# A change to a kernel

A Trainium2 kernel in raw Bass. Each change is traced through the code before it is run; then its result is given, and at the end why.

## The inputs

From the reference program:

~~~python
kernel_name = 'mk_gnn_resnorm_d1_gnn_r8_773865'
_drawn_inputs = setup_inputs
def setup_inputs(seed: int=0):
    np.random.seed(seed)
    _w = jnp.asarray
    def _rec_inputs():
        import jax
        import jax.numpy as jnp
        _gk = jax.random.key(seed)
        x = -0.0003713 + 1 * jax.random.normal(jax.random.fold_in(_gk, 1), (12500, 256), jnp.float32)
        src = jax.random.randint(jax.random.fold_in(_gk, 2), (200000,), 0, 12500, jnp.int32)
        dst = jax.random.randint(jax.random.fold_in(_gk, 3), (200000,), 0, 12500, jnp.int32)
        _o = jnp.argsort(dst, stable=True)
        src = src[_o]
        dst = dst[_o]
        edge_weight = jax.random.uniform(jax.random.fold_in(_gk, 12), (200000,), jnp.float32, 0.0, 0.999998)
        return (x, src, dst, edge_weight)
    x, src, dst, edge_weight = _rec_inputs()
    def _L0_gnn_setup():
        import jax, jax.numpy as jnp
        import numpy as np
        N_NODES = 6250
        N_EDGES = 100000
        IN_DIM, HID_DIM, OUT_DIM, N_HEADS = (256, 256, 64, 4)
        ATT_DIM = OUT_DIM * 2 + 1
        key = jax.random.key(seed)
        ks = jax.random.split(key, 8)
        s = 0.05
        return {'x': jax.random.normal(ks[0], (N_NODES, IN_DIM), dtype=jnp.float32), 'idx': jax.random.randint(ks[1], (2, N_EDGES), 0, N_NODES, dtype=jnp.int32), 'elem': jax.random.uniform(ks[2], (N_EDGES,), dtype=jnp.float32), 'W1': jax.random.normal(ks[3], (N_HEADS, IN_DIM, HID_DIM), dtype=jnp.float32) * s, 'b1': jnp.zeros((N_HEADS, HID_DIM), jnp.float32), 'W2': jax.random.normal(ks[4], (N_HEADS, HID_DIM, OUT_DIM), dtype=jnp.float32) * s, 'b2': jnp.zeros((N_HEADS, OUT_DIM), jnp.float32), 'A1': jax.random.normal(ks[5], (N_HEADS, ATT_DIM, ATT_DIM), dtype=jnp.float32) * s, 'ab1': jnp.zeros((N_HEADS, ATT_DIM), jnp.float32), 'A2': jax.random.normal(ks[6], (N_HEADS, ATT_DIM, 1), dtype=jnp.float32) * s, 'ab2': jnp.zeros((N_HEADS, 1), jnp.float32)}
    _L0_gnn_all = _L0_gnn_setup()
    _L0_gnn_in = {k: v for k, v in _L0_gnn_all.items() if k in ('W1', 'b1', 'W2', 'b2', 'A1', 'ab1', 'A2', 'ab2')}
    del _L0_gnn_all
    return {'x': x, 'src': src, 'dst': dst, 'edge_weight': edge_weight, 'L0_gnn_W1': _L0_gnn_in['W1'], 'L0_gnn_b1': _L0_gnn_in['b1'], 'L0_gnn_W2': _L0_gnn_in['W2'], 'L0_gnn_b2': _L0_gnn_in['b2'], 'L0_gnn_A1': _L0_gnn_in['A1'], 'L0_gnn_ab1': _L0_gnn_in['ab1'], 'L0_gnn_A2': _L0_gnn_in['A2'], 'L0_gnn_ab2': _L0_gnn_in['ab2']}
def setup_inputs(seed=0):
    import zlib
    import numpy as np
    out = dict(_drawn_inputs(seed))
    spreads = {'L0_gnn_b1': (0.0, 0.1),
     'L0_gnn_b2': (0.0, 0.1),
     'L0_gnn_ab1': (0.0, 0.8),
     'L0_gnn_ab2': (0.0, 2.0)}
    factors = {'edge_weight': 8.0, 'L0_gnn_A1': 8.0, 'L0_gnn_A2': 8.0}
    for name, (base, spread) in spreads.items():
        noise = np.random.default_rng([zlib.crc32(name.encode()), seed]).standard_normal(out[name].shape)
        drawn = base * np.exp(spread * noise) if base else spread * noise
        out[name] = jnp.asarray(drawn.astype(out[name].dtype))
    for name, factor in factors.items():
        out[name] = (out[name] * factor).astype(out[name].dtype)
    return out
~~~

## The kernel

This version passes the check below. Parts that the changes do not touch are left out, as marked.

~~~python
from contextlib import ExitStack
import concourse.bass as bass
from concourse import mybir
ALU = mybir.AluOpType
ACT = mybir.ActivationFunctionType
F32 = mybir.dt.float32
I32 = mybir.dt.int32
BF16 = mybir.dt.bfloat16
AX_X = mybir.AxisListType.X
def gnn_layer(nc, x, src, dst, weight, W1, b1, W2, b2, A1, ab1, A2, ab2, out):
    N, D = x.shape
    E = src.shape[0]
    H, _, HID = W1.shape
    DO = W2.shape[2]
    AT = 2 * DO + 1
    P = 128
    WN = 125
    W = N // WN
    GROUPS = W // 4
    EP = 125
    EC = E // EP
# ... lines 22 to 24 left out
    CH = 4
    CHUNKS = LOT // CH
    assert N == WN * W and E == EP * EC and CPI * GROUPS == EC and CHUNKS * CH * SUBS == CPI
    ZW = H * AT
# ... lines 29 to 41 stand in the diff
    HI, LO = 16, 8
# ... lines 43 to 49 stand in the diff
    p_table = nc.dram_tensor("p_table", (N, 3 * ZW), BF16, kind="Internal").ap()
    records = nc.dram_tensor("records", (P * NT, 4), F32, kind="Internal").ap()
    shift_rows = nc.dram_tensor("shift_rows", (NSB, H), F32, kind="Internal").ap()
    ctx = ExitStack()
    with ctx:
        def sb(name, shape, dt=F32):
            return ctx.enter_context(nc.sbuf_tensor(name, shape, dt))
        def sem(name):
# ... lines 58 to 64 stand in the diff
        ones_b = sb("ones_b", [P, P], BF16)
        before = sb("before", [P, P], BF16)
        iota_row = sb("iota_row", [P, WN])
        iota_win = sb("iota_win", [P, CH, W], BF16)
# ... lines 69 to 75 stand in the diff
        e_val = sb("e_val", [P, RING, H])
        tile_max = sb("tile_max", [P, SPB, H])
        head_max = sb("head_max", [H, SPB])
        max_diag = sb("max_diag", [H, SPB, H])
        shift = sb("shift", [P, SPB, H])
        e_sh = sb("e_sh", [P, RING, H])
        drop = sb("drop", [P, SPB, H])
        decay = sb("decay", [P, SPB, H])
# ... lines 84 to 93 stand in the diff
            used[0] += n
            return acc[:, used[0] - n:used[0]]
        w1_s = carve(KC * H * HID).rearrange("p (k h n) -> p k h n", k=KC, h=H)
        w2_s = carve(MC * P).rearrange("p (m n) -> p m n", m=MC)
        ad_s = carve(2 * 2 * HALF).rearrange("p (q u n) -> p q u n", q=2, u=2)
# ... lines 99 to 126 left out
        def carve_z(n):
            used_z[0] += n
            return z[:, used_z[0] - n:used_z[0]]
# ... lines 130 to 140 left out
        counts = carve_z(W)
        sizes_i = carve_z(W).bitcast(I32)
        sizes = carve_z(W)
        ends = carve_z(W)
# ... lines 145 to 158 stand in the diff
        s_edge_step = sem("s_edge_step")
        s_a_step = sem("s_a_step")
        s_a_rows = sem("s_a_rows")
# ... lines 162 to 193 left out
        s_oh = sem("s_oh")
        s_count = sem("s_count")
        s_carry = sem("s_carry")
# ... lines 197 to 212 stand in the diff
        s_e_leaky = sem("s_e_leaky")
        s_bias_mask = sem("s_bias_mask")
        s_head_max = sem("s_head_max")
# ... lines 216 to 218 left out
        s_shift_all = sem("s_shift_all")
        s_tmax = sem("s_tmax")
# ... lines 221 to 225 left out
        s_w = sem("s_w")
        s_wf = sem("s_wf")
        s_agg = sem("s_agg")
# ... lines 229 to 248 left out
        CG = 5
        CGROUPS = W // CG
        CR = 4
# ... lines 252 to 281 stand in the diff
        N_PARTS = 7
        N_TAB_STEPS = 15
        N_EMPTY = -(-NT * 4 // (SB * 4 * 16))
        N_TAB = -(-NT // 512)
        def live(i, k, off):
            return not isinstance(i, int) or 0 <= i * SPB + k + off < NSB
        def since(eng, semaphore, count):
            if not (isinstance(count, int) and count <= 0):
                eng.wait_ge(semaphore, count)
# ... lines 291 to 298 left out
        def finish_pipeline(eng, step):
            for k in range(CR):
                step(0, k)
            with eng.Fori(1, CGROUPS // CR) as i:
                for k in range(CR):
                    step(i, k)
            step(CGROUPS // CR, 0)
            step(CGROUPS // CR, 1)
        def win_at(pack, j):
# ... lines 308 to 324 stand in the diff
            sp.dma_start(weight_f[0:EP, :], weight.rearrange("(p c) -> p c", p=EP)).then_inc(s_edges, 16)
            sp.dma_start(dst_i[0:EP, :], dst.rearrange("(p c) -> p c", p=EP)).then_inc(s_edges, 16)
            for k in range(KC):
# ... lines 328 to 336 left out
            sp.dma_start(ab1_b, ab1.rearrange("(a h) n -> a (h n)", a=1).to_broadcast([P, ZW])).then_inc(s_weights, 16)
# ... lines 338 to 363 left out
            def group(g):
# ... lines 365 to 373 left out
            for slot in range(2):
                for r in range(3):
                    sp.dma_start(p_win[WN + r:WN + r + 1, slot, :], a_parts[0:1, :]).then_inc(s_a_rows, 16)
            sp.wait_ge(s_a_rows, 16 * 6)
            sp.wait_ge(s_tab_step, N_TAB_STEPS)
# ... lines 379 to 387 stand in the diff
                for v in range(2):
                    done = sp.value_load(end_prev[0:1, bass.ds(g * 2 + v, 1)], min_val=1, max_val=NT + 1)
                    sp.wait_ge(s_z_mm, done)
                    sp.dma_start(p_win[0:WN, v, :], p_w[bass.ds(g, 1), v, :, :].rearrange("a p n -> (a p) n")).then_inc(s_win[v], 16)
                    sp.wait_ge(s_win[v], g * 16 + 16)
                    sp.sem_inc(s_win_ready, 1)
            x_c = x.rearrange("(g w p) n -> g p w n", w=CG, p=WN)
            sp.wait_ge(s_acc, NT)
            sp.wait_ge(s_shift_all, NSB)
# ... lines 397 to 409 left out
        def _(pool):
# ... lines 411 to 459 left out
            def scatter(g):
                for s in range(SUBS):
                    pool.wait_ge(s_at, g * 2 * SUBS + 2 * s + 2)
                    pool.sem_inc(s_passed, 1)
                    for c in range(LOT):
                        pool.indirect_dma_start(
                            out=records, out_offset=bass.IndirectOffsetOnAxis(ap=pos_at[0:EP, s, c:c + 1], axis=0),
                            in_=rec_out[0:EP, s, 4 * c:4 * c + 4], in_offset=None, compute_op=ALU.bypass).then_inc(s_scat[s], 16)
            loop(pool, GROUPS, scatter)
            pool.wait_ge(s_start, 1)
            rec_b = rec[:, :, :].bitcast(BF16)
# ... lines 471 to 484 stand in the diff
                    pool.wait_ge(s_shift, i * SPB + (k - 1))
                    pool.sem_inc(s_passed, 1)
# ... lines 487 to 514 stand in the diff
            pool.memset(c_eps, EPS).then_inc(s_c_const, 1)
            pool.iota(c_id, [[SC, KS]], base=0, channel_multiplier=1, allow_small_or_imprecise_dtypes=True).then_inc(s_c_const, 1)
            def add_x(i, k):
                if live_c(i, k, 0):
                    g = i * CR + k
                    pool.wait_ge(s_c_y, g + 1)
                    pool.wait_ge(s_c_x[k % 2], i * (8 * CR) + (k // 2 + 1) * 16)
                    pool.sem_inc(s_passed, 1)
                    pool.tensor_tensor(c_y[0:WN, k, :, :], c_y[0:WN, k, :, :], c_x[0:WN, k % 2, :, :], ALU.add).then_inc(s_c_add, 1)
            finish_pipeline(pool, add_x)
        @block.tensor
        def _(pe):
            pe.wait_ge(s_const, 13)
            pe.matmul(psum[:, 0, 0:HCOL * LO], zeros_b, ones_b[:, 0:HCOL * LO], start=True, stop=False,
                      skip_group_check=True).then_inc(s_hist, 1)
            def count_windows(g):
                for b in range(2):
                    pe.wait_ge(s_hist_oh, g * 2 + b + 1)
                    for c in range(0, HB, HCOL):
                        mm = pe.matmul(psum[:, 0, 0:HCOL * LO], hi_oh[0:EP, b, c:c + HCOL, :].rearrange("p c n -> p (c n)"),
# ... lines 535 to 543 left out
            def prefix(g, q):
# ... lines 545 to 548 left out
                for c in range(CH):
# ... lines 550 to 552 left out
                    mm = pe.matmul(o[:, c * W:(c + 1) * W], before[0:EP, :], oh, start=False, stop=(c == CH - 1),
                                   skip_group_check=True)
                mm.then_inc(s_count, 1)
            def hidden(g, m):
# ... lines 557 to 561 left out
                for k in range(KC):
                    mm = pe.matmul(psum[:, 2 + m % 2, 0:NG], w1_s[:, k, h, c * P:(c + 1) * P], x_t[:, k, :],
                                   start=(k == 0), stop=(k == KC - 1))
                mm.then_inc(s_h_mm, 1)
            def feats(g, q):
                if q:
                    pe.wait_ge(s_f_ev, g * 2 + 1)
                for m in range(MC // 2 * q, MC // 2 * (q + 1)):
                    pe.wait_ge(s_h_ev, g * MC + m + 1)
                    mm = pe.matmul(psum[:, 4, 0:NG], w2_s[:, m, :], h_t[:, m, :], start=(m == MC // 2 * q),
                                   stop=(m == MC // 2 * (q + 1) - 1))
                mm.then_inc(s_f_mm, 1)
            def window(g, w):
# ... lines 575 to 580 left out
                for q in range(2):
                    mm = pe.matmul(psum[0:WN, 5 + q, 0:HALF], f_t[:, q, at], ad_s[:, q, 0, :], start=True, stop=True)
                mm.then_inc(s_p_mm, 1)
                since(pe, s_t_ev, n)
                for q in range(2):
                    mm = pe.transpose(psum[0:WN, 7, q * P:(q + 1) * P], f_t[:, q, at], ident[:, :])
                mm.then_inc(s_t_mm, 1)
                since(pe, s_q_ev, n)
                for q in range(2):
                    mm = pe.matmul(psum[0:WN, 2 + q, 0:HALF], f_t[:, q, at], ad_s[:, q, 1, :], start=True, stop=True)
# ... lines 591 to 595 left out
            def group(g):
# ... lines 597 to 599 left out
                for c in range(KC):
                    for w in range(4):
                        mm = pe.transpose(psum[:, [7, 4][c], w * WN:(w + 1) * WN], x_rows[0:WN, w, c * P:(c + 1) * P],
# ... lines 603 to 609 left out
            pe.wait_ge(s_carry, EC // CH + 1)
# ... lines 611 to 613 left out
            pe.matmul(psum[0:W, 1, 0:1], ends[0:1, :], ones_f[0:1, 0:1], start=True, stop=True).then_inc(s_tab_mm, 1)
            pe.wait_ge(s_base, 6)
            for n, o in enumerate(range(0, NT, 512)):
                m = min(512, NT - o)
# ... lines 618 to 657 stand in the diff
                    pe.transpose(psum[0:H, 7, 0:P], tile_max[:, (k - 1) % SPB, :], ident[:, :]).then_inc(s_tmax_t, 1)
                def max_to_all():
                    pe.wait_ge(s_diag, i * SPB + k)
# ... lines 661 to 688 stand in the diff
                mm = pe.matmul(psum[:, 0, 0:W * H], ones_f[0:SC, :], c_pick[0:SC, k, :, :].rearrange("p w h -> p (w h)"),
                               start=(k == 0), stop=(k == KS - 1))
            mm.then_inc(s_c_factor, 1)
        @block.scalar
        def _(act):
            act.wait_ge(s_weights, N_W)
            def group(g):
                act.wait_ge(s_xt_mm, g + 1)
                since(act, s_h_mm, g * MC)
                for c in range(KC):
                    act.activation(x_t[:, c, :], psum[:, [7, 4][c], 0:NG], ACT.Copy).then_inc(s_xt, 1)
# ... lines 700 to 704 left out
                for q in range(2):
                    act.wait_ge(s_f_mm, g * 2 + q + 1)
                    act.activation(f_t[:, q, :], psum[:, 4, 0:NG], ACT.Identity, bias=b2_s[:, q:q + 1]).then_inc(s_f_ev, 1)
                for w in range(4):
# ... lines 709 to 711 left out
                    act.activation(p_out[0:WN, w % 2, 0:ZW], p_f[0:WN, :], ACT.Copy).then_inc(s_p_hi, 1)
                    act.wait_ge(s_q_mm, n + 1)
                    since(act, s_qf_st[w % 2], g * 32 + w // 2 * 16)
                    act.activation(qf_out[0:WN, w % 2, 0:ZW].rearrange("p (q n) -> p q n", q=2), psum[0:WN, 2:4, 0:HALF],
                                   ACT.Copy).then_inc(s_q_ev, 1)
                    act.wait_ge(s_p_rest, n + 1)
# ... lines 718 to 729 stand in the diff
                    op.then_inc(s_wf, 1)
                def exps():
                    o, kk = (k - 1) % SPB * SB, (k - 1) % SPB
                    act.wait_ge(s_esh, i * SPB + k)
                    act.activation(z_t[:, o:o + SB, ZW:QW].rearrange("p t (h f) -> p t h f", f=HF)[:, :, :, DO],
# ... lines 735 to 755 stand in the diff
            act.wait_ge(s_c_const, 2)
            o_c = out.rearrange("(g w p) n -> g p w n", w=CG, p=WN)
            def scale(i, k):
                g = i * CR + k
                if live_c(i, k, -1):
                    b = (k - 1) % CR
                    act.wait_ge(s_c_var, g)
                    act.activation(c_sd[0:WN, b, :], c_mv[0:WN, b, :, 1], ACT.Sqrt, bias=c_eps[0:WN, :]).then_inc(s_c_std, 1)
# ... lines 764 to 775 left out
        def _(dve):
# ... lines 777 to 846 left out
            def sort_pick(g, s, q):
# ... lines 848 to 855 left out
                for c in range(CH):
                    own = count_t[0:EP, q % 2, c * W:(c + 1) * W]
                    op = dve.scalar_tensor_tensor(out=own, in0=own, scalar=1.0,
                                                  in1=win_oh[0:EP, q % 2, c, :], op0=ALU.mult, op1=ALU.mult,
                                                  accum_out=pos_f[0:EP, s, q * CH + c:q * CH + c + 1])
# ... lines 861 to 897 left out
            def group(g):
# ... lines 899 to 909 left out
            dve.tensor_copy(end_col[0:W, :], psum[0:W, 1, 0:1]).then_inc(s_base, 1)
            dve.wait_ge(s_base, 5)
            dve.tensor_scalar(win_done[0:W, :], win_iota[0:W, :], end_col[0:W, :], None, ALU.is_ge).then_inc(s_base, 1)
            for n, o in enumerate(range(0, NT, 512)):
                m = min(512, NT - o)
# ... lines 915 to 934 stand in the diff
                dve.wait_ge(s_tab_step, n + 2)
                op().then_inc(s_tab_step, 1)
            assert len(table_steps) + 2 == N_TAB_STEPS
# ... lines 938 to 953 left out
            dve.memset(acc[:, :], 0.0).then_inc(s_acc_zero, 1)
            dve.memset(shift[:, SPB - 1, :], LOW).then_inc(s_acc_zero, 1)
            dve.wait_ge(s_acc_zero, 2)
            dve.wait_ge(s_start, 1)
            rec_b = rec[:, :, :].bitcast(BF16)
            def step(i, k):
                def tile(off, j):
                    return i * RING + (k + off) * SB + j
# ... lines 962 to 970 stand in the diff
                    dve.tensor_tensor(ev, er, bias_mask[:, o:o + SB, :], ALU.add).then_inc(s_e_bias, 1)
                def leaky():
                    dve.wait_ge(s_e_bias, sbn(0))
                    dve.scalar_tensor_tensor(out=ev, in0=ev, scalar=0.2, in1=ev, op0=ALU.mult, op1=ALU.max).then_inc(s_e_leaky, 1)
                def tiles_max():
                    dve.wait_ge(s_e_leaky, sbn(0))
                    dve.tensor_reduce(tile_max[:, kk, :], ev.rearrange("p t h -> p h t"), AX_X, ALU.max).then_inc(s_tmax, 1)
                def heads_max():
                    dve.wait_ge(s_tmax_t, sbn(0))
                    dve.tensor_reduce(head_max[:, kk:kk + 1], psum[0:H, 7, 0:P], AX_X, ALU.max).then_inc(s_head_max, 1)
                def diagonal():
                    dve.wait_ge(s_head_max, sbn(0))
                    dve.tensor_scalar(max_diag[:, kk, :], ident[0:H, 0:H], head_max[:, kk:kk + 1], None, ALU.mult).then_inc(s_diag, 1)
# ... lines 984 to 990 stand in the diff
                    dve.tensor_tensor(e_sh[:, o:o + SB, :], ev,
                                      shift[:, kk, :].unsqueeze(1).to_broadcast([P, SB, H]), ALU.subtract).then_inc(s_esh, 1)
# ... lines 993 to 1036 stand in the diff
            dve.tensor_copy(c_last[:, :], last_sb[:, :]).then_inc(s_c_last, 1)
            dve.wait_ge(s_c_shifts, 32)
            dve.tensor_tensor(c_shift[0:SC], c_shift[0:SC], shift_all[0:SC, NSB - 1:NSB, :].to_broadcast([SC, KS, H]), ALU.subtract)\
               .then_inc(s_c_diff, 1)
            dve.wait_ge(s_c_last, 1)
            dve.wait_ge(s_c_const, 2)
            for k in range(KS):
                dve.tensor_scalar(c_oh[0:SC, k, :], c_last[0:SC, :], c_id[0:SC, k:k + 1], None, ALU.is_equal).then_inc(s_c_onehot, 1)
            dve.wait_ge(s_c_onehot, KS)
            dve.wait_ge(s_c_exp, 1)
            for k in range(KS):
                dve.tensor_tensor(c_pick[0:SC, k, :, :], c_oh[0:SC, k, :].unsqueeze(2).to_broadcast([SC, W, H]),
                                  c_exp[0:SC, k, :].unsqueeze(1).to_broadcast([SC, W, H]), ALU.mult).then_inc(s_c_pick, 1)
# ... lines 1050 to 1093 left out
def kernel(**inputs):
# ... lines 1095 to 1099 left out
    arrays, args = {}, []
    for name in _INS:
        a = _np.ascontiguousarray(inputs[name])
        arrays[f"in_{name}_dram"] = a
        args.append(nc.dram_tensor(f"in_{name}_dram", a.shape, _mybir.dt.from_np(a.dtype), kind="ExternalInput").ap())
    args.append(nc.dram_tensor("out_0_dram", arrays["in_x_dram"].shape, _mybir.dt.float32, kind="ExternalOutput").ap())
# ... lines 1106 to 1108 left out
~~~

## The check

Each version is built for the chip and then run in the instruction-level simulator with its race detector on. The run must end, and the outputs must be finite and agree with the reference within bounds. A version can fail by a data race, a semaphore race, a deadlock, NaN or inf, wrong values, a read of memory that it has not written, or a refusal by the build. The simulator fills memory that was never written with NaN and refuses most reads of bytes that still belong to an earlier tile.

## Change 1, to the kernel above

~~~diff
--- before.py
+++ after.py
@@ -29,13 +29,18 @@
     HF = DO + 1
     QW = ZW + H * HF
     HALF = 2 * AT
-    SB = 4
-    RING = 16
+    SB = 8
+    RING = 24
     SPB = RING // SB
     NT = (E + W * (P - 1)) // P
-    NT = -(-NT // RING) * RING
+    NT = -(-NT // SB) * SB
     NSB = NT // SB
-    BODIES = NT // RING
+    BODIES = NSB // SPB - 1
+    PEH = 1
+    NA = (H - PEH) * AT if PEH else HALF
+    NB = ZW - NA
+    ZB = 3
+    HALF_SB = SB // 2
     KC = D // P
     MC = H * HID // P
     NG = 4 * WN
@@ -43,7 +48,6 @@
     HCOL = P // HI
     HB = 32
     assert HI <= W <= HI * LO and EC % (2 * HB) == 0
-    PE_ADDS = (0, 1)
     EPS = 1e-5
     LOW = -1e30
     qf_table = nc.dram_tensor("qf_table", (N, QW), F32, kind="Internal").ap()
@@ -58,7 +62,6 @@
             return ctx.enter_context(nc.semaphore(name))
         acc = sb("acc", [P, max(W * H * HF, 25600)])
         z = sb("z", [P, RING * QW])
-        rec_all = sb("rec_all", [P, NT * 4])
         p_win = sb("p_win", [P, 2, 3 * ZW], BF16)
         ident = sb("ident", [P, P])
         ones_f = sb("ones_f", [P, P])
@@ -69,7 +72,7 @@
         a2_b = sb("a2_b", [P, ZW])
         ab2_b = sb("ab2_b", [P, H])
         onehot = sb("onehot", [P, RING, P])
-        onehot_t = sb("onehot_t", [P, RING // 2, P], BF16)
+        onehot_t = sb("onehot_t", [P, SB, P], BF16)
         rec = sb("rec", [P, RING, 4])
         bias_mask = sb("bias_mask", [P, RING, H])
         e_raw = sb("e_raw", [P, RING, H])
@@ -84,10 +87,10 @@
         shift_all = sb("shift_all", [P, NSB, H])
         last_sb = sb("last_sb", [P, W], I32)
         end_prev = sb("end_prev", [1, W], I32)
-        win_pack = sb("win_pack", [1, NSB], I32)
+        win_pack = sb("win_pack", [1, NT // 4], I32)
         psum = ctx.enter_context(nc.psum_tensor("psum", [P, 8, 512], F32))
         win_of = onehot[0:1, :, :].rearrange("p t n -> p (t n)").bitcast(I32)[:, 0:NT]
-        row_tmp = onehot_t[0:1, :, :].rearrange("p t n -> p (t n)").bitcast(I32)[:, 0:NSB]
+        row_tmp = onehot_t[0:1, :, :].rearrange("p t n -> p (t n)").bitcast(I32)[:, 0:NT // 4]
         assert NT <= RING * P
         used = [0]
         def carve(n):
@@ -145,14 +148,13 @@
         end_col = carve_z(1)
         zeros_b = carve_z(P // 2 + 1).bitcast(BF16)[:, 0:P]
         win_done = carve_z(NT // 2).bitcast(BF16)
+        weight_f = carve_z(EC)
         assert used_z[0] <= RING * QW
-        weight_f = rec_all[:, 0:EC]
         empty = p_win[:, :, :].rearrange("p a n -> p (a n)").bitcast(F32)[:, 0:SB * 4 * 16]
         p_flat = p_win[:, :, :].rearrange("p a n -> p (a n)")
         shift_flat = shift_all[:, :, :].rearrange("p s h -> p (s h)")
         z_t = z[:, :].rearrange("p (t n) -> p t n", t=RING)
         acc_w = acc[:, 0:W * H * HF].rearrange("p (w n) -> p w n", w=W)
-        rec_words = rec_all[:, :].rearrange("p (t n) -> p t n", n=4)
         s_const = sem("s_const")
         s_weights = sem("s_weights")
         s_edges = sem("s_edges")
@@ -197,16 +199,16 @@
         s_pos = sem("s_pos")
         s_at = sem("s_at")
         s_scat = [sem(f"s_scat{n}") for n in range(SUBS)]
-        s_rec_first = sem("s_rec_first")
-        s_rec_all = sem("s_rec_all")
         s_start = sem("s_start")
         s_win = [sem(f"s_win{n}") for n in range(2)]
         s_win_ready = sem("s_win_ready")
-        s_rec = sem("s_rec")
+        s_rec = [sem(f"s_rec{n}") for n in range(SPB)]
         s_onehot = sem("s_onehot")
         s_oht_mm = sem("s_oht_mm")
         s_oht = sem("s_oht")
         s_z_mm = sem("s_z_mm")
+        s_z_added = sem("s_z_added")
+        s_z_free = sem("s_z_free")
         s_gather = [sem(f"s_gather{n}") for n in range(RING)]
         s_dot = sem("s_dot")
         s_e_bias = sem("s_e_bias")
@@ -252,30 +254,33 @@
         SC = next(NSB // n for n in range(1, NSB) if NSB % n == 0 and NSB // n <= P)
         KS = NSB // SC
         assert CGROUPS * CG == W and CGROUPS % CR == 0
-        used_c = [0, 0]
-        def carve_c(n, arena):
-            used_c[arena] += n
-            return (z, rec_all)[arena][:, used_c[arena] - n:used_c[arena]]
-        c_x = carve_c(2 * CG * D, 0).rearrange("p (b w n) -> p b w n", b=2, w=CG)
-        c_y = carve_c(CR * CG * D, 0).rearrange("p (b w n) -> p b w n", b=CR, w=CG)
-        c_o = carve_c(2 * CG * D, 0).rearrange("p (b w n) -> p b w n", b=2, w=CG)
+        used_c = [0]
+        def carve_c(n):
+            used_c[0] += n
+            return z[:, used_c[0] - n:used_c[0]]
+        c_x = carve_c(2 * CG * D).rearrange("p (b w n) -> p b w n", b=2, w=CG)
+        c_y = carve_c(CR * CG * D).rearrange("p (b w n) -> p b w n", b=CR, w=CG)
+        c_o = carve_c(2 * CG * D).rearrange("p (b w n) -> p b w n", b=2, w=CG)
+        c_id = carve_c(KS)
+        c_last = carve_c(W)
+        c_shift = carve_c(KS * H).rearrange("p (k h) -> p k h", k=KS)
+        c_exp = carve_c(KS * H).rearrange("p (k h) -> p k h", k=KS)
+        c_oh = carve_c(KS * W).rearrange("p (k w) -> p k w", k=KS)
+        c_pick = carve_c(KS * W * H).rearrange("p (k w h) -> p k w h", k=KS, w=W)
+        c_s = carve_c(W * H).rearrange("p (w h) -> p w h", w=W)
+        c_d = carve_c(W * H).rearrange("p (w h) -> p w h", w=W)
+        c_k = carve_c(W * H).rearrange("p (w h) -> p w h", w=W)
+        c_st = carve_c(CR * CG * 6).rearrange("p (b w n) -> p b w n", b=CR, w=CG)
+        c_mv = carve_c(CR * CG * 2).rearrange("p (b w n) -> p b w n", b=CR, w=CG)
+        c_sd = carve_c(CR * CG).rearrange("p (b w) -> p b w", b=CR)
+        c_is = carve_c(CR * CG).rearrange("p (b w) -> p b w", b=CR)
+        c_nb = carve_c(CR * CG).rearrange("p (b w) -> p b w", b=CR)
+        c_eps = carve_c(1)
         assert used_c[0] <= RING * QW
-        c_id = carve_c(KS, 1)
-        c_last = carve_c(W, 1)
-        c_shift = carve_c(KS * H, 1).rearrange("p (k h) -> p k h", k=KS)
-        c_exp = carve_c(KS * H, 1).rearrange("p (k h) -> p k h", k=KS)
-        c_oh = carve_c(KS * W, 1).rearrange("p (k w) -> p k w", k=KS)
-        c_pick = carve_c(KS * W * H, 1).rearrange("p (k w h) -> p k w h", k=KS, w=W)
-        c_s = carve_c(W * H, 1).rearrange("p (w h) -> p w h", w=W)
-        c_d = carve_c(W * H, 1).rearrange("p (w h) -> p w h", w=W)
-        c_k = carve_c(W * H, 1).rearrange("p (w h) -> p w h", w=W)
-        c_st = carve_c(CR * CG * 6, 1).rearrange("p (b w n) -> p b w n", b=CR, w=CG)
-        c_mv = carve_c(CR * CG * 2, 1).rearrange("p (b w n) -> p b w n", b=CR, w=CG)
-        c_sd = carve_c(CR * CG, 1).rearrange("p (b w) -> p b w", b=CR)
-        c_is = carve_c(CR * CG, 1).rearrange("p (b w) -> p b w", b=CR)
-        c_nb = carve_c(CR * CG, 1).rearrange("p (b w) -> p b w", b=CR)
-        c_eps = carve_c(1, 1)
-        assert used_c[1] <= NT * 4
+        def z_one(slot):
+            return psum[:, slot % ZB, 0:NA] if PEH == 1 else psum[:, slot % ZB * 2, 0:NA]
+        def z_two(slot):
+            return psum[:, 3, slot % ZB * NB:(slot % ZB + 1) * NB] if PEH == 1 else psum[:, slot % ZB * 2 + 1, 0:NB]
         block = ctx.enter_context(nc.Block())
         N_W = 16 * (KC + MC + 2 * H + 5 + 2)
         N_EDGE = 13
@@ -308,17 +313,14 @@
             return nc.s_assert_within((pack // (1 << 7 * j)) % 128 if j else pack % 128, 0, W - 1,
                                       skip_runtime_bounds_check_because="the table is clipped at W - 1")
         def pipeline(eng, step):
-            step(-1, 2)
-            step(-1, 3)
+            step(-1, SPB - 1)
             for k in range(SPB):
                 step(0, k)
-            with eng.Fori(1, BODIES - 1) as i:
+            with eng.Fori(1, BODIES) as i:
                 for k in range(SPB):
                     step(i, k)
-            for k in range(SPB):
-                step(BODIES - 1, k)
-            step(BODIES, 0)
-            step(BODIES, 1)
+            for n in range(BODIES * SPB, NSB + 2):
+                step(n // SPB, n % SPB)
         @block.sync
         def _(sp):
             sp.dma_start(src_i[0:EP, :], src.rearrange("(p c) -> p c", p=EP)).then_inc(s_edges, 16)
@@ -379,9 +381,8 @@
             for n in range(SUBS):
                 sp.wait_ge(s_scat[n], 16 * LOT * GROUPS)
             rec_d = records.rearrange("(p t) n -> p (t n)", p=P)
-            sp.dma_start(rec_all[:, 0:RING * 4], rec_d[:, 0:RING * 4]).then_inc(s_rec_first, 16)
-            sp.dma_start(rec_all[:, RING * 4:], rec_d[:, RING * 4:]).then_inc(s_rec_all, 16)
-            sp.wait_ge(s_rec_first, 16)
+            sp.dma_start(rec[:, 0:SB, :].rearrange("p t n -> p (t n)"), rec_d[:, 0:SB * 4]).then_inc(s_rec[0], 16)
+            sp.wait_ge(s_rec[0], 16)
             sp.sem_inc(s_start, 1)
             p_w = p_table.rearrange("(g v p) n -> g v p n", v=2, p=WN)
             with sp.Fori(0, W // 2) as g:
@@ -471,14 +472,8 @@
             def step(i, k):
                 def tile(off, j):
                     return i * RING + (k + off) * SB + j
-                def take_records():
-                    o = (k + 2) % SPB * SB
-                    if isinstance(i, int) and (i, k) == (0, 2):
-                        pool.wait_ge(s_rec_all, 16)
-                    if live(i, k, -2):
-                        pool.wait_ge(s_tmax, i * SPB + k - 1)
-                    pool.tensor_copy(rec[:, o:o + SB, :], rec_words[:, bass.ds(tile(2, 0), SB), :]).then_inc(s_rec, 1)
-                    pool.wait_ge(s_rec, i * SPB + k + 3)
+                o = (k + 1) % SPB * SB
+                def bias_masks():
                     pool.tensor_tensor(bias_mask[:, o:o + SB, :], ab2_b[:, :].unsqueeze(1).to_broadcast([P, SB, H]),
                                        rec_b[:, o:o + SB, 5:6].to_broadcast([P, SB, H]), ALU.add).then_inc(s_bias_mask, 1)
                 def keep_shift():
@@ -487,28 +482,22 @@
                     pool.tensor_copy(shift_all[:, bass.ds(i * SPB + (k - 2), 1), :].rearrange("p a h -> p (a h)"),
                                      shift[:, (k - 2) % SPB, :]).then_inc(s_shift_all, 1)
                 def gather(j):
-                    slot = ((k + 1) * SB + j) % RING
                     if j == 0:
-                        pool.wait_ge(s_rec, i * SPB + k + 2)
-                    if live(i, k, -3):
-                        pool.wait_ge(s_agg, tile(-3, j) + 1)
+                        pool.wait_ge(s_rec[(k + 1) % SPB], i * 16 + ((k + 1) // SPB + 1) * 16)
+                    if live(i, k, -2):
+                        pool.wait_ge(s_agg, tile(-2, j) + 1)
                     pool.sem_inc(s_passed, 1)
                     pool.indirect_dma_start(
-                        out=z_t[:, slot, :], out_offset=None, in_=qf_table,
-                        in_offset=bass.IndirectOffsetOnAxis(ap=rec[:, slot, 3:4].bitcast(I32), axis=0),
-                        compute_op=ALU.bypass).then_inc(s_gather[slot], 16)
-                if live(i, k, 2):
-                    take_records()
-                if live(i, k, 1):
-                    gather(0)
-                if live(i, k, -2):
-                    keep_shift()
-                if live(i, k, 1):
-                    gather(1)
-                if live(i, k, 1):
-                    gather(2)
-                if live(i, k, 1):
-                    gather(3)
+                        out=z_t[:, o + j, :], out_offset=None, in_=qf_table,
+                        in_offset=bass.IndirectOffsetOnAxis(ap=rec[:, o + j, 3:4].bitcast(I32), axis=0),
+                        compute_op=ALU.bypass).then_inc(s_gather[o + j], 16)
+                for j in range(SB):
+                    if live(i, k, 1):
+                        gather(j)
+                    if j == 0 and live(i, k, 1):
+                        bias_masks()
+                    if j == 1 and live(i, k, -2):
+                        keep_shift()
             pipeline(pool, step)
             pool.wait_ge(s_acc, NT)
             pool.wait_ge(s_shift_all, NSB)
@@ -618,40 +607,36 @@
                 pe.matmul(psum[0:1, 2 + n, 0:m], ones_b[0:W, 0:1], win_done[0:W, o:o + m], start=True, stop=True).then_inc(s_tab_mm, 1)
             pe.wait_ge(s_start, 1)
             pe.sem_inc(s_z_mm, 1)
-            def z_parts(t, slot, w, lap):
-                pe.wait_ge(s_win_ready, w + 1)
-                for half in range(2):
-                    for part in range(3):
-                        mm = pe.matmul(psum[:, slot % 2 * 2 + half, 0:HALF], onehot_t[:, slot % (RING // 2), :],
-                                       p_flat[:, bass.ds((w % 2) * (3 * ZW) + (part * ZW + half * HALF), HALF)],
-                                       start=(part == 0), stop=(part == 2 and half not in PE_ADDS))
-                pe.wait_ge(s_gather[slot], lap * 16 + 16)
-                for half in PE_ADDS:
-                    mm = pe.matmul(psum[:, slot % 2 * 2 + half, 0:HALF], ident[:, :],
-                                   z_t[:, slot, half * HALF:(half + 1) * HALF], start=False, stop=True)
-                mm.then_inc(s_z_mm, 1)
             def step(i, k):
                 def tile(off, j):
                     return i * RING + (k + off) * SB + j
-                def sum_up(off, j):
-                    t, slot = tile(off, j), ((k + off) * SB + j) % RING
+                def sum_up(j):
+                    t, slot = tile(-2, j), ((k - 2) * SB + j) % RING
                     pe.wait_ge(s_wf, t + 1)
                     since(pe, s_acc, t - 1)
-                    pe.matmul(psum[:, 4 + slot % 2, 0:H * HF], onehot[:, slot, :], z_t[:, slot, ZW:QW], start=True, stop=True)\
+                    pe.matmul(psum[:, 4 + j % 2, 0:H * HF], onehot[:, slot, :], z_t[:, slot, ZW:QW], start=True, stop=True)\
                       .then_inc(s_agg, 1)
                 def hidden_src(j):
-                    slot = (k * SB + j) % RING
-                    w = win_at(pack, j)
-                    if j == 0:
-                        pe.wait_ge(s_oht, i * SPB + k + 1)
-                    since(pe, s_dot, tile(0, j) - 1)
-                    z_parts(tile(0, j), slot, w, i)
-                def turn():
-                    pe.wait_ge(s_onehot, i * SPB + k + 3)
-                    if live(i, k, 1):
-                        pe.wait_ge(s_oht, i * SPB + k + 2)
-                    for j in range(SB):
-                        mm = pe.transpose(psum[:, 6, j * P:(j + 1) * P], onehot[:, ((k + 2) * SB + j) % RING, :], ident[:, :])
+                    t, slot = tile(0, j), k * SB + j
+                    w = win_at(packs[j // 4], j % 4)
+                    if j % HALF_SB == 0:
+                        pe.wait_ge(s_oht, (i * SPB + k) * 2 + (j // HALF_SB + 1))
+                    since(pe, s_z_free, t - (ZB - 1))
+                    pe.wait_ge(s_win_ready, w + 1)
+                    for o, n, to in ((0, NA, z_one(slot)), (NA, NB, z_two(slot))):
+                        for part in range(3):
+                            mm = pe.matmul(to, onehot_t[:, j, :], p_flat[:, bass.ds((w % 2) * (3 * ZW) + (part * ZW + o), n)],
+                                           start=(part == 0), stop=(part == 2 and not (o and PEH)), skip_group_check=True)
+                    if PEH:
+                        pe.wait_ge(s_gather[slot], i * 16 + 16)
+                        mm = pe.matmul(z_two(slot), ident[:, :], z_t[:, slot, NA:ZW], start=False, stop=True, skip_group_check=True)
+                    mm.then_inc(s_z_mm, 1)
+                def turn(off, u):
+                    group = (i * SPB + (k + off)) * 2 + u
+                    pe.wait_ge(s_onehot, group + 1)
+                    since(pe, s_oht, group)
+                    for j in range(HALF_SB):
+                        mm = pe.transpose(psum[:, 6, j * P:(j + 1) * P], onehot[:, ((k + off) * SB + u * HALF_SB + j) % RING, :], ident[:, :])
                     mm.then_inc(s_oht_mm, 1)
                 def max_t():
                     pe.wait_ge(s_tmax, i * SPB + k)
@@ -661,28 +646,21 @@
                     pe.matmul(psum[:, 7, P:P + H], ones_f[0:H, :], max_diag[:, (k - 1) % SPB, :], start=True, stop=True)\
                       .then_inc(s_max_b, 1)
                 if live(i, k, 0):
-                    pack = pe.value_load(win_pack[0:1, bass.ds(i * SPB + k, 1)], min_val=0, max_val=(1 << 28) - 1)
-                    hidden_src(0)
-                if live(i, k, -2):
-                    sum_up(-2, 1)
-                if live(i, k, 0):
-                    hidden_src(1)
-                if live(i, k, -2):
-                    sum_up(-2, 2)
-                if live(i, k, -1):
-                    max_t()
-                if live(i, k, 0):
-                    hidden_src(2)
-                if live(i, k, -2):
-                    sum_up(-2, 3)
-                if live(i, k, -1):
-                    max_to_all()
-                if live(i, k, 0):
-                    hidden_src(3)
-                if live(i, k, 2):
-                    turn()
-                if live(i, k, -1):
-                    sum_up(-1, 0)
+                    packs = [pe.value_load(win_pack[0:1, bass.ds((i * SPB + k) * (SB // 4) + q, 1)], min_val=0, max_val=(1 << 28) - 1)
+                             for q in range(SB // 4)]
+                for j in range(SB):
+                    if live(i, k, 0):
+                        hidden_src(j)
+                    if j == SB // 4 and live(i, k, 0):
+                        turn(0, 1)
+                    if j == SB // 4 and live(i, k, -1):
+                        max_t()
+                    if j == SB // 2 and live(i, k, -1):
+                        max_to_all()
+                    if j == SB - SB // 4 and live(i, k, 1):
+                        turn(1, 0)
+                    if live(i, k, -2):
+                        sum_up(j)
             pipeline(pe, step)
             pe.wait_ge(s_c_pick, KS)
             for k in range(KS):
@@ -718,12 +696,14 @@
                     act.activation(p_out[0:WN, w % 2, ZW:2 * ZW], p_f[0:WN, :], ACT.Copy).then_inc(s_p_mid, 1)
             loop(act, GROUPS, group)
             act.wait_ge(s_start, 1)
+            rec_d = records.rearrange("(p t) n -> p (t n)", p=P)
             def step(i, k):
                 def tile(off, j):
                     return i * RING + (k + off) * SB + j
-                def weight(off, j):
-                    slot = ((k + off) * SB + j) % RING
-                    act.wait_ge(s_w, i * SPB + (k + off) + 1)
+                def weight(j):
+                    slot = ((k - 1) * SB + j) % RING
+                    if j == 0:
+                        act.wait_ge(s_w, i * SPB + k)
                     for h in range(H):
                         o = ZW + h * HF
                         op = act.activation(z_t[:, slot, o:o + DO], z_t[:, slot, o:o + DO], ACT.Copy, scale=z_t[:, slot, o + DO:o + HF])
@@ -735,21 +715,28 @@
                                    e_sh[:, o:o + SB, :], ACT.Exp).then_inc(s_w, 1)
                     act.wait_ge(s_drop, i * SPB + k)
                     act.activation(decay[:, kk, :], drop[:, kk, :], ACT.Exp).then_inc(s_decay, 1)
-                def take_turned():
-                    o = k % 2 * SB
-                    act.wait_ge(s_oht_mm, i * SPB + k + 3)
-                    if live(i, k, 0):
-                        act.wait_ge(s_z_mm, tile(0, SB - 1) + 2)
-                    act.activation(onehot_t[:, o:o + SB, :].rearrange("p t n -> p (t n)"), psum[:, 6, :], ACT.Copy).then_inc(s_oht, 1)
-                if live(i, k, -2):
-                    weight(-2, 2)
-                    weight(-2, 3)
-                if live(i, k, 2):
-                    take_turned()
+                def take_turned(off, u):
+                    group = (i * SPB + (k + off)) * 2 + u
+                    act.wait_ge(s_oht_mm, group + 1)
+                    if live(i, k, off - 1):
+                        act.wait_ge(s_z_mm, tile(off - 1, u * HALF_SB + HALF_SB - 1) + 2)
+                    act.activation(onehot_t[:, u * HALF_SB:(u + 1) * HALF_SB, :].rearrange("p t n -> p (t n)"),
+                                   psum[:, 6, 0:HALF_SB * P], ACT.Copy).then_inc(s_oht, 1)
+                def load_records():
+                    kn = (k + 2) % SPB
+                    act.dma_start(rec[:, kn * SB:(kn + 1) * SB, :].rearrange("p t n -> p (t n)"),
+                                  rec_d[:, bass.ds((i * SPB + (k + 2)) * (SB * 4), SB * 4)]).then_inc(s_rec[kn], 16)
+                if live(i, k, 0):
+                    take_turned(0, 1)
                 if live(i, k, -1):
                     exps()
-                    weight(-1, 0)
-                    weight(-1, 1)
+                if live(i, k, 2):
+                    load_records()
+                for j in range(SB):
+                    if live(i, k, -1):
+                        weight(j)
+                    if j == SB // 4 - 1 and live(i, k, 1):
+                        take_turned(1, 0)
             pipeline(act, step)
             act.wait_ge(s_c_diff, 1)
             act.activation(c_exp[0:SC], c_shift[0:SC], ACT.Exp).then_inc(s_c_exp, 1)
@@ -915,20 +902,20 @@
                 dve.wait_ge(s_tab_mm, n + 2)
                 dve.tensor_scalar(win_of[:, o:o + m], psum[0:1, 2 + n, 0:m], float(W - 1), None, ALU.min).then_inc(s_base, 1)
             dve.wait_ge(s_base, 6 + N_TAB)
-            quarter = win_of[:, :].rearrange("p (s j) -> p j s", j=SB)
+            quarter = win_of[:, :].rearrange("p (s j) -> p j s", j=4)
             table_steps = [
                 lambda: dve.tensor_copy(win_pack[:, :], quarter[:, 0, :]),
-                lambda: dve.tensor_scalar(row_tmp[:, 0:NSB], quarter[:, 1, :], 7, None, ALU.logical_shift_left),
-                lambda: dve.tensor_tensor(win_pack[:, :], win_pack[:, :], row_tmp[:, 0:NSB], ALU.bitwise_or),
-                lambda: dve.tensor_scalar(row_tmp[:, 0:NSB], quarter[:, 2, :], 14, None, ALU.logical_shift_left),
-                lambda: dve.tensor_tensor(win_pack[:, :], win_pack[:, :], row_tmp[:, 0:NSB], ALU.bitwise_or),
-                lambda: dve.tensor_scalar(row_tmp[:, 0:NSB], quarter[:, 3, :], 21, None, ALU.logical_shift_left),
-                lambda: dve.tensor_tensor(win_pack[:, :], win_pack[:, :], row_tmp[:, 0:NSB], ALU.bitwise_or),
+                lambda: dve.tensor_scalar(row_tmp[:, :], quarter[:, 1, :], 7, None, ALU.logical_shift_left),
+                lambda: dve.tensor_tensor(win_pack[:, :], win_pack[:, :], row_tmp[:, :], ALU.bitwise_or),
+                lambda: dve.tensor_scalar(row_tmp[:, :], quarter[:, 2, :], 14, None, ALU.logical_shift_left),
+                lambda: dve.tensor_tensor(win_pack[:, :], win_pack[:, :], row_tmp[:, :], ALU.bitwise_or),
+                lambda: dve.tensor_scalar(row_tmp[:, :], quarter[:, 3, :], 21, None, ALU.logical_shift_left),
+                lambda: dve.tensor_tensor(win_pack[:, :], win_pack[:, :], row_tmp[:, :], ALU.bitwise_or),
                 lambda: dve.memset(end_prev[:, :], 1),
                 lambda: dve.tensor_scalar(end_prev[:, 2:W], ends[0:1, 0:W - 2], 1.0 / P, 1.0, ALU.mult, ALU.add),
                 lambda: dve.tensor_scalar(sizes[:, :], ends[:, :], 1.0 / P, -1.0, ALU.mult, ALU.add),
                 lambda: dve.tensor_scalar(last_sb[:, :], sizes[:, :], 0.0, None, ALU.max),
-                lambda: dve.tensor_scalar(last_sb[:, :], last_sb[:, :], 2, None, ALU.logical_shift_right),
+                lambda: dve.tensor_scalar(last_sb[:, :], last_sb[:, :], SB.bit_length() - 1, None, ALU.logical_shift_right),
                 lambda: dve.memset(last_sb[:, W - 1:W], NSB - 1),
             ]
             for n, op in enumerate(table_steps):
@@ -962,9 +949,34 @@
                 def sbn(off):
                     return i * SPB + (k + off)
                 if live(i, k, -2):
-                    pack = dve.value_load(win_pack[0:1, bass.ds(sbn(-2), 1)], min_val=0, max_val=(1 << 28) - 1)
+                    packs = [dve.value_load(win_pack[0:1, bass.ds(sbn(-2) * (SB // 4) + q, 1)], min_val=0, max_val=(1 << 28) - 1)
+                             for q in range(SB // 4)]
                 kk, kp, o = (k - 1) % SPB, (k - 2) % SPB, (k - 1) % SPB * SB
                 ev, er = e_val[:, o:o + SB, :], e_raw[:, o:o + SB, :]
+                def add_rows(j):
+                    slot = k * SB + j
+                    dve.wait_ge(s_gather[slot], i * 16 + 16)
+                    dve.wait_ge(s_z_mm, tile(0, j) + 2)
+                    if PEH:
+                        own = z_t[:, slot, 0:NA]
+                        dve.tensor_tensor(own, own, z_one(slot), ALU.add).then_inc(s_z_added, 1)
+                        for h in range(H - PEH, H):
+                            op = dot(slot, h, z_two(slot)[:, h * AT - NA:(h + 1) * AT - NA])
+                        op.then_inc(s_z_free, 1)
+                    else:
+                        own = z_t[:, slot, 0:ZW].rearrange("p (q n) -> p q n", q=2)
+                        dve.tensor_tensor(own, own, psum[:, slot % 2 * 2:slot % 2 * 2 + 2, 0:HALF], ALU.add).then_inc(s_z_free, 1)
+                def dot(slot, h, of):
+                    own = z_t[:, slot, h * AT:(h + 1) * AT]
+                    return dve.scalar_tensor_tensor(out=own, in0=of, scalar=0.0, in1=a2_b[:, h * AT:(h + 1) * AT],
+                                                    op0=ALU.max, op1=ALU.mult, accum_out=e_raw[:, slot, h:h + 1])
+                def own_dot(j, h):
+                    slot = k * SB + j
+                    if h == 0:
+                        dve.wait_ge(s_z_added if PEH else s_z_free, tile(0, j) + 1)
+                    op = dot(slot, h, z_t[:, slot, h * AT:(h + 1) * AT])
+                    if h == H - PEH - 1:
+                        op.then_inc(s_dot, 1)
                 def bias():
                     dve.wait_ge(s_dot, tile(-1, SB - 1) + 1)
                     dve.wait_ge(s_bias_mask, sbn(0))
@@ -984,7 +996,7 @@
                 def new_shift():
                     dve.wait_ge(s_max_b, sbn(0))
                     since(dve, s_shift, sbn(-1))
-                    since(dve, s_shift_all, i * SPB + k - 3)
+                    since(dve, s_shift_all, sbn(-2))
                     dve.tensor_tensor(shift[:, kk, :], psum[:, 7, P:P + H], shift[:, kp, :], ALU.max).then_inc(s_shift, 1)
                 def shifted():
                     dve.wait_ge(s_shift, sbn(0))
@@ -993,44 +1005,40 @@
                     dve.tensor_tensor(drop[:, kk, :], shift[:, kp, :], shift[:, kk, :], ALU.subtract).then_inc(s_drop, 1)
                 def add_sums(j):
                     t = tile(-2, j)
-                    a = acc[0:WN, bass.ds(win_at(pack, j) * (H * HF), H * HF)]
+                    a = acc[0:WN, bass.ds(win_at(packs[j // 4], j % 4) * (H * HF), H * HF)]
                     dve.wait_ge(s_decayed, sbn(-1)) if j == 0 else dve.wait_ge(s_acc, t)
                     dve.wait_ge(s_agg, t + 1)
                     dve.tensor_tensor(a, a, psum[0:WN, 4 + j % 2, 0:H * HF], ALU.add).then_inc(s_acc, 1)
                 def decay_sums():
-                    a = acc[0:WN, bass.ds(win_at(pack, 0) * (H * HF), H * HF)].rearrange("p (h f) -> p h f", h=H)
+                    a = acc[0:WN, bass.ds(win_at(packs[0], 0) * (H * HF), H * HF)].rearrange("p (h f) -> p h f", h=H)
                     dve.wait_ge(s_decay, sbn(-1))
                     since(dve, s_acc, tile(-2, 0))
                     dve.tensor_tensor(a, a, decay[0:WN, (k - 2) % SPB, :].unsqueeze(2).to_broadcast([WN, H, HF]), ALU.mult)\
                        .then_inc(s_decayed, 1)
-                def onehots():
-                    oo = (k + 2) % SPB * SB
-                    dve.wait_ge(s_rec, sbn(2) + 1)
-                    if live(i, k, -2):
-                        dve.wait_ge(s_agg, tile(-2, SB - 1) + 1)
-                    dve.tensor_tensor(onehot[:, oo:oo + SB, 0:WN], iota_row[:, :].unsqueeze(1).to_broadcast([P, SB, WN]),
-                                      rec[:, oo:oo + SB, 0:1].to_broadcast([P, SB, WN]), ALU.is_equal)
-                    dve.tensor_copy(onehot[:, oo:oo + SB, WN:P], rec_b[:, oo:oo + SB, 2:5]).then_inc(s_onehot, 1)
-                after = [[[(-1, bias)], [(-1, leaky)], [(-1, tiles_max), (-2, decay_sums)], [(-2, add_sums, 0)]],
-                         [[(-1, heads_max)], [(-1, diagonal)], [(-2, add_sums, 1)], [(-1, new_shift)]],
-                         [[(-1, shifted)], [(-2, add_sums, 2)], [(2, onehots)], []],
-                         [[], [(-2, add_sums, 3)], [], []]]
+                def onehots(off, u):
+                    oo = ((k + off) * SB + u * HALF_SB) % RING
+                    dve.wait_ge(s_rec[(k + off) % SPB], i * 16 + ((k + off) // SPB + 1) * 16)
+                    if live(i, k, off - 3):
+                        dve.wait_ge(s_agg, tile(off - 3, u * HALF_SB + HALF_SB - 1) + 1)
+                    dve.tensor_tensor(onehot[:, oo:oo + HALF_SB, 0:WN], iota_row[:, :].unsqueeze(1).to_broadcast([P, HALF_SB, WN]),
+                                      rec[:, oo:oo + HALF_SB, 0:1].to_broadcast([P, HALF_SB, WN]), ALU.is_equal)
+                    dve.tensor_copy(onehot[:, oo:oo + HALF_SB, WN:P], rec_b[:, oo:oo + HALF_SB, 2:5]).then_inc(s_onehot, 1)
+                Q = SB // 4
+                before_row = {0: [(0, onehots, 0, 1), (-2, decay_sums)], 2 * Q: [(1, onehots, 1, 0)]}
+                chain = {0: [(-1, bias), (-1, leaky), (-1, tiles_max)], Q: [(-1, heads_max), (-1, diagonal)],
+                         2 * Q: [(-1, new_shift), (-1, shifted)]}
                 for j in range(SB):
-                    for h in range(H):
-                        if live(i, k, 0):
-                            slot = k * SB + j
-                            if h == 0:
-                                dve.wait_ge(s_z_mm, tile(0, j) + 2)
-                            own = z_t[:, slot, h * AT:(h + 1) * AT]
-                            z_sum = psum[:, slot % 2 * 2 + h // 2, h % 2 * AT:(h % 2 + 1) * AT]
-                            op = dve.scalar_tensor_tensor(out=own, in0=z_sum, scalar=0.0,
-                                                          in1=a2_b[:, h * AT:(h + 1) * AT], op0=ALU.max, op1=ALU.mult,
-                                                          accum_out=e_raw[:, slot, h:h + 1])
-                            if h == H - 1:
-                                op.then_inc(s_dot, 1)
-                        for off, work, *args in after[j][h]:
-                            if live(i, k, off):
-                                work(*args)
+                    for off, work, *args in before_row.get(j, []):
+                        if live(i, k, off):
+                            work(*args)
+                    if live(i, k, 0):
+                        add_rows(j)
+                    between = [(-2, add_sums, j)] + chain.get(j, [])
+                    for n in range(max(H - PEH, len(between))):
+                        if n < len(between) and live(i, k, between[n][0]):
+                            between[n][1](*between[n][2:])
+                        if n < H - PEH and live(i, k, 0):
+                            own_dot(j, n)
             pipeline(dve, step)
             dve.wait_ge(s_acc, NT)
             dve.wait_ge(s_shift_all, NSB)
~~~

### Trace

1. Hunks in diff order.
 - Constants: `SB` 4→8, `RING` 16→24, so SPB=3. `BODIES` is redefined. `PEH`, `NA`, `NB`, `ZB` and `HALF_SB` are new.
 - SBUF: `rec_all` goes. `onehot_t`, `win_pack`, `row_tmp` are resized. `weight_f` and the small `c_*` tiles move into `z`.
 - Semaphores: `s_rec` becomes three. `s_z_added` and `s_z_free` are new. `s_rec_first` and `s_rec_all` go.
 - PSUM: `z_one` uses banks 0-2. `z_two` puts three column blocks in bank 3.
 - `pipeline` gets a new prologue and tail.
 - SP loads only the first records.
 - Pool: `take_records` goes, and `bias_masks` and the gathers are re-timed.
 - PE: `hidden_src`, `turn`, `sum_up`. ACT: `take_turned`, `load_records`, `weight`. DVE: `add_rows`, `own_dot`, half-size `onehots`, two packs per step, a shift by 3.

2. Numbers. W=100, NT=212700//128=1661, rounded up to 1664; NSB=208; BODIES=69-1=68. AT=129, ZW=516, QW=776, NA=387, NB=129. The pipeline runs superblock -1, then 0-2, then 3-203 in the loop, then 204-209. Superblock 207 is reached at offset -2 by step 209. Loop offsets -3 to +2 stay within 0-205. Nothing is skipped or repeated.

3. Space per partition.
 - Added: `z` 8*776*4=24832, `onehot` 4096, `rec` 128, the four `RING`×H tiles 512. Total 29568.
 - Removed: `rec_all` 26624, `shift_all` 3328, and a few small tiles. The total shrinks.
 - `win_pack` still holds 416 words; `row_tmp` needs 416 of 512.
 - The `c_*` carve is 10240+2539=12779 words of 18624. `weight_f` adds 1600 to a carve that fitted 12416, so its assert holds.
 - `NT*4/512` is 13 exactly; the fill loop is left out.

4. Does `weight_f` in `z` survive until its use? Gathers write `z` only after `s_start`, which SP raises after all `s_scat` waits. The `c_*` writes follow `pool.wait_ge(s_acc, NT)` on Pool and the same wait on DVE and SP. By then every `sum_up` has been read out, so the gathered rows are finished with.

5. Records. At step k ACT loads superblock k+2 into the ring third that held k-1.
 - Its last readers are the gathers, `bias_masks` at Pool step k-2, and `onehots` at DVE steps k-2 and k-1.
 - ACT first passes `act.wait_ge(s_esh, i * SPB + k)`, which follows the dots and bias of k-1, hence all of those.
 - Counts: superblock 0 needs `s_rec[0]` at -16+32=16; superblock 1 needs `s_rec[1]` at 16; superblock 3 needs `s_rec[0]` at 32. Each third has its own semaphore, and its next load follows the earlier waits. The suspicion of mixed DMA completions closes here.

6. `onehot` and `onehot_t`.
 - At step k, `onehots(1, 0)` overwrites the first half of k-2 and waits `s_agg` for tile(-2, 3). `onehots(0, 1)` waits for tile(-3, 7). Both wait for the PE reads.
 - `take_turned(1, 0)` waits `s_z_mm` for tile(0, 3); `take_turned(0, 1)` waits for tile(-1, 7). `s_z_mm` starts at 1, so the +2 is right.
 - Groups go 0, 1, 2,... on DVE, PE and ACT. PE waits `s_oht` 1 for tile 0 and 2 for tile 4.
 - Bank 6 is rewritten only after `since(pe, s_oht, group)`.

7. Could the engines lock? At j=2 PE issues `turn(0, 1)`, whose onehots DVE issues before row 0. `max_t` needs DVE's j=0 chain, and `heads_max` at j=2 follows it. `max_to_all` at j=4 needs `diagonal` from j=2, and `new_shift` at j=4 follows it. `turn(1, 0)` at j=6 needs onehots issued before row 4, which need `sum_up(3)`. ACT's weights for k-2 were issued at step k-1. Pool's gather j waits for `sum_up(j)` of k-2, in the same order. `keep_shift` asks only for superblock k-2's shift. No cycle appears.

8. `z_one`. 24 is a multiple of 3, so slot%3 equals tile%3. `since(pe, s_z_free, t - (ZB - 1))` makes PE's tile t wait until tiles 0 to t-3 are free: tile 3 waits for 1, tile 4 for 2. Tile 3 thus reuses bank 0 after tile 0 has been read. Tiles t, t+1 and t+2 occupy three different banks.

9. `z_two`: `psum[:, 3, slot % ZB * NB:(slot % ZB + 1) * NB]`. Tiles 0, 1, 2 use columns 0-128, 129-257, 258-386 of one bank, and NB*3=387 fits in 512. Does `start=True` of tile 1 spoil tile 0's sum? Each tile's three parts and its `ident` matmul are issued consecutively on PE, and the Trainium skill's PSUM page says matmuls complete in program order and that `first_mm` clears bits, not data. Tile 0's group is closed before tile 1's first clear, so the values are safe from the flag.

10. Does anything keep PE out of bank 3 while DVE reads it? DVE at tile 0 waits `s_z_mm` ≥ 2, adds `z_one(0)`, then runs `dot(slot, h, z_two(slot)[...])`, which reads bank 3 and increments `s_z_free` to 1. PE at tile 1 has t-2=-1, so `since` issues no wait; it needs only `s_oht` (waited for at tile 0) and `s_win_ready`, then writes bank 3, and waits for `s_gather[1]` only before its `ident` matmul. Tile 2 is likewise unrestrained. In a middle trip, t=600: PE waits `s_z_free` ≥ 598, so only tiles through 597 are known free. DVE may be reading tile 598 or 599 in bank 3 while PE writes tile 600 there. Both accesses cover all 128 partitions, so the quadrants coincide.

11. Could another wait order them? `s_wf` and `s_acc` in `sum_up` concern tiles of k-2, and `s_oht` concerns the one-hot halves. None waits for the head-3 dot of tile t-1. The skill's PSUM page states that a TensorE write and a VectorE read in one bank and quadrant collide even at disjoint columns, raise `PSUM_COLLISION` and return wrong data, and that guards must go by bank. The ping-pong in `4 + j % 2` keeps to that rule; bank 3 does not. The finding stands.

12. Remaining places.
 - The `own_dot` calls wait `s_z_added` before reading the sum. The head-3 dot overwrites `z_t[:, slot, NA:ZW]` only after `s_z_mm`, so after the `ident` matmul read it.
 - Each DVE instruction takes one PSUM tensor.
 - Bank 7: `max_t` of the next superblock needs `s_tmax`, later in DVE order than `new_shift`. Closed.
 - `last_sb` shifts by 3, matching SB=8, and the pack still takes four windows, read as `packs[j // 4]`.

13. Forecast. Arithmetic, deadlock, space and slot reuse all close. One fault remains: unordered PE writes and DVE reads in bank 3, from tile 1 onward on nearly every tile. Columns are disjoint, so a checker that compares only bytes would let it through; that is the chief doubt. As a bank conflict it is met first, as a data race.

Verdict before the run: it fails with a data race (chance of passing: 42 in 100).

### Result

The version failed with a data race.

~~~text
PsumBankConflict: PSUM bank conflict (core 0): DVE READ(psum) and the earlier PE WRITE(psum) both use PSUM bank 3, partitions 0-31, and nothing orders them: the earlier instruction is PE instruction #4825 and engine DVE is only synchronized with PE instructions through #4818.
Prior Instruction I-2159 :  PE Matmult wait:S[s_gather1]>=16 out=[dt.float32@psum_set+1665:[[4096, 128], [1, 129]]] in=[dt.float32@z_set+1163:[[18624, 128], [1, 129]], dt.float32@ident_set:[[128, 128], [1, 128]]] start_tensor_calc=False stop_tensor_calc=True tile_size=(128, 128) tile_position=(0, 0)  update:S[s_z_mm]++1
Current Instruction I-8756 : DVE TensorScalarPtr out=[dt.float32@z_set+387:[[18624, 128], [1, 129]], dt.float32@e_raw_set+3:[[96, 128], [1, 1]]] in=[dt.float32@psum_set+1536:[[4096, 128], [1, 129]], 0, dt.float32@a2_b_set+387:[[516, 128], [1, 129]]] op0=AluOpType.max reverse0=False op1=AluOpType.mult reverse1=False apply_transpose=False is_tensor_scalar_addr=False is_scalar_tensor_tensor=True is_tensor_tensor_scan=False negate_second_output=False  update:S[s_z_free]++1
~~~

## Trying a fix

Step 10 found it: PE instruction #4825 is tile 1's `ident` matmul into bank 3 (`psum_set+1665`), while DVE's tile 0 dot reads `psum_set+1536` and is synchronized only through #4818. PE must wait for the preceding tile's `s_z_free` before any `z_two` write.

~~~diff
--- before.py
+++ after.py
@@ -625,4 +625,6 @@
                     pe.wait_ge(s_win_ready, w + 1)
                     for o, n, to in ((0, NA, z_one(slot)), (NA, NB, z_two(slot))):
+                        if o and PEH:
+                            since(pe, s_z_free, t)
                         for part in range(3):
                             mm = pe.matmul(to, onehot_t[:, j, :], p_flat[:, bass.ds((w % 2) * (3 * ZW) + (part * ZW + o), n)],
~~~

Tile t-1's dot raises `s_z_free` to t, so every bank 3 write of tile t now follows that read, while `z_one` keeps its three banks. The new risk is a deadlock, but everything DVE needs before row t-1's dot, including `max_t`, `max_to_all` and the earlier `sum_up` calls, is issued before PE's tile t. Space is unchanged. A second fault hidden behind this early stop remains the main doubt. Chance of passing: 83 in 100.

The patched version passed the check.

The pass confirms that ordering each `z_two` group behind the preceding tile's `s_z_free` removes the bank 3 conflict, without the feared deadlock; the patched version was not run on a chip. The patch cures the fault. It gives up overlap: the last products and `ident` matmul wait for the preceding head-3 dot. PE's own order now also holds `z_one` to one tile ahead, so the wait for `t - (ZB - 1)` adds nothing.

## Why change 1 failed

The deciding rule is in the Trainium skill's page on PSUM: guard by bank × quadrant, not by address, so disjoint columns do not help. Before the change, each tile wrote the bank pair `slot % 2 * 2 + half`, and `since(pe, s_dot, tile(0, j) - 1)` held PE until the tile that last used that pair was read. By that page a chip would be harmed too when the two accesses overlap: `PSUM_COLLISION`, with mostly wrong data read.

The trace in hindsight. Steps 9 to 11 decided it, and they hold. Recounted: 1664 tiles, 208 superblocks, `BODIES` 68, 29568 bytes added, 2539 words in the small carve, `s_z_free` ≥ 598 at tile 600. Step 1 is loose on one small point: `onehot_t`, `win_pack` and `row_tmp` get new size expressions but keep their sizes (8 tiles, 416 words and 416 words), which does not touch the verdict. Step 13's doubt about a checker that "compares only bytes" is settled: the check reports conflicts by bank and partitions. The absence of a deadlock argued in step 7 is supported by the patched version, which keeps the same step order and adds one wait. In step 3 the fill loop is left out, and the step says so.

To carry over. When a PSUM rotation gains a stage by packing several tiles into one bank, check that the producer's waits cover the reader on another engine of every tile in that bank that shares a 32-partition quadrant with the write, not just the reader of the same columns.
